# A change to a kernel

A Trainium2 kernel in raw Bass for eight cores. Each change is traced through the code before it is run; then its result is given, and at the end why.

## The inputs

From the reference program:

~~~python
kernel_name = 'mk_seq_postln_d1_jaxref_1024_7bf56a'
~~~

The reference program's inputs, by name, type and shape, before any split over the cores:

~~~text
L0_attn_h: float32 [8, 4096, 1024]
L0_attn_W_dkv: float32 [1024, 128]
L0_attn_b_dkv: float32 [128]
L0_attn_W_dq: float32 [1024, 128]
L0_attn_b_dq: float32 [128]
L0_attn_W_uk: float32 [128, 768]
L0_attn_b_uk: float32 [768]
L0_attn_W_uv: float32 [128, 1024]
L0_attn_b_uv: float32 [1024]
L0_attn_W_uq: float32 [128, 768]
L0_attn_b_uq: float32 [768]
L0_attn_W_qr: float32 [128, 256]
L0_attn_b_qr: float32 [256]
L0_attn_W_kr: float32 [1024, 256]
L0_attn_b_kr: float32 [256]
L0_attn_W_o: float32 [1024, 1024]
L0_attn_b_o: float32 [1024]
L0_ffn_kernel: float32 [1024, 1024]
L0_ffn_bias: float32 [1024]
L0_ffn_a: float32 [1024, 16]
L0_ffn_b: float32 [16, 1024]
~~~

## The kernel

This version passes the check below. Parts that the changes do not touch are left out, as marked.

~~~python
import numpy as np
import ml_dtypes
import concourse.bass as bass
import concourse.mybir as mybir
from concourse.bass_utils import run_bass_kernel_spmd
from contextlib import ExitStack
F32 = mybir.dt.float32
BF16 = mybir.dt.bfloat16
AF = mybir.ActivationFunctionType
ALU = mybir.AluOpType
AX = mybir.AxisListType
bfdt = ml_dtypes.bfloat16
D = 1024
H = 16
NP = H // 2
RANK = 16
MAGIC = 12582912.0
def _host_layout(inp, S):
# ... lines 19 to 54 left out
    cosT = np.zeros((128, S), f32)
    sinT = np.zeros((128, S), f32)
# ... lines 57 to 61 left out
    def rows(W):
        n = W.shape[1]
        return W.reshape(8, 128, n).transpose(1, 0, 2).reshape(128, 8 * n)
    small = np.concatenate(
        [np.asarray(inp["L0_attn_b_dkv"], f32).reshape(128, 1),
# ... lines 67 to 72 stand in the diff
        ident=np.eye(128, dtype=f32).astype(bfdt),
        b_uv=np.asarray(inp["L0_attn_b_uv"], f32).reshape(1, 1024),
        b_o=np.asarray(inp["L0_attn_b_o"], f32).reshape(1, 1024),
        b_ffn=np.asarray(inp["L0_ffn_bias"], f32).reshape(1, 1024),
        Wdkv_l=rows(np.asarray(inp["L0_attn_W_dkv"], f32)),
        Wdq_l=rows(np.asarray(inp["L0_attn_W_dq"], f32)),
# ... lines 79 to 85 stand in the diff
    "ld_ht0", "ld_ht1", "ld_ht2", "ld_ht3", "ld_tabk0", "ld_tabk1", "ld_h0", "ld_tabq", "st_cq0", "st_cq1",
    "st_rk0", "st_rk1",
    "ld_krot0", "ld_krot1", "ld_cq", "st_rqa", "st_rqc",
    "ld_qr0", "ld_qr1", "ld_qr2", "ld_qr3", "ld_qr4", "ld_qr5", "ld_qr6", "ld_qr7",
    "ld_rec", "st_wo", "st_wf", "ld_wj0", "ld_wj1", "st_max", "ld_max",
    "ld_wo0", "ld_wo1", "ld_wo2", "ld_wo3", "ld_wf0", "ld_wf1", "ld_wf2", "ld_wf3", "ld_wfk",
    "ld_x0", "ld_x1", "st_x0", "st_x1", "st_out0", "st_out1",
# ... lines 93 to 102 stand in the diff
    NKC = S // 128
    NSP = S // 512
    NPAIR = NQT * NP
    NG = NPAIR * NKC
    TU = NP * NKC
    LAST = NQT - 1
    nc = bass.Bass("TRN2", target_bir_lowering=False)
    dr = {}
    def din(name, shape, dt=F32):
        dr[name] = nc.dram_tensor(name, list(shape), dt, kind="ExternalInput").ap()
    din("h", (S, D))
    din("hG", (NSP, 128, 4096))
    din("Wdkv_l", (128, 1024))
    din("Wdq_l", (128, 1024))
    din("Wq_cat", (128, 1024))
    din("Wk_cat", (128, 1024))
    din("Wqr_jm", (128, 256))
    din("Wkr_l", (128, 2048))
# ... lines 121 to 127 stand in the diff
    din("ident", (128, 128), BF16)
    din("small", (128, 6 + 2 * NP))
    din("b_uv", (1, 1024))
    din("b_o", (1, 1024))
    din("b_ffn", (1, 1024))
    out_d = nc.dram_tensor("out", [S, D], F32, kind="ExternalOutput").ap()
    def scratch(name, shape, dt):
        return nc.dram_tensor(name, list(shape), dt, kind="Internal").ap()
# ... lines 136 to 142 left out
    sbt = nc.alloc_sbuf_tensor
    Ksb = sbt("Ksb", [128, NP * S], BF16)
    Vsb = sbt("Vsb", [128, NKC * 1024], BF16)
    Qsb = sbt("Qsb", [128, NP * 512], BF16)
    Psb = sbt("Psb", [128, 4096], BF16)
    osb = sbt("osb", [128, 2 * NP * 512], BF16)
    wbuf = sbt("wbuf", [128, 8192], BF16)
    X = sbt("X", [128, 2048], F32)
# ... lines 151 to 157 stand in the diff
    ident_sb = sbt("ident_sb", [128, 128], BF16)
    ones_sb = sbt("ones_sb", [128, 32], BF16)
    cq_sb = sbt("cq_sb", [128, 512], BF16)
    cos_sb = sbt("cos_sb", [128, 512], BF16)
    sin_sb = sbt("sin_sb", [128, 512], BF16)
    qra = sbt("qra", [128, 512], BF16)
    qrs = sbt("qrs", [128, 512], BF16)
# ... lines 165 to 171 stand in the diff
    bqr_sb, bkr_sb = small_sb[:, 2 + 2 * NP:4 + 2 * NP], small_sb[:, 4 + 2 * NP:6 + 2 * NP]
    eps_sb = sbt("eps_sb", [128, 1], F32)
    bns = sbt("bns", [128, 12], F32)
    mv = sbt("mv", [128, 2], F32)
    vare = sbt("vare", [128, 1], F32)
    half_sb = sbt("half_sb", [128, 1], F32)
    rstd = sbt("rstd", [128, 1], F32)
    gmax = sbt("gmax", [128, 9], F32)
    scl = sbt("scl", [128, 3], F32)
    wjs = sbt("wjs", [128, 4 * 32], F32)
    assert nc.sbuf_bytes_remaining >= 0
    PS = nc.alloc_psum_tensor("PS", [128, 4096], F32)
    PSb = PS.ap().bitcast(BF16)
    def bank(b):
        return PS[:, 512 * b:512 * (b + 1)]
    def Xh(n, half):
        return X[:, 1024 * (n % 2) + 512 * half:1024 * (n % 2) + 512 * (half + 1)]
    def Xt(n):
        return X[:, 1024 * (n % 2):1024 * (n % 2 + 1)]
# ... lines 191 to 193 left out
    def osb_tok(qt, sub, c):
        o = 4096 * (qt % 2) + 512 * c + 128 * sub
        return osb[:, o:o + 128]
# ... lines 197 to 205 left out
    cqst = (x1b[:, 0:512], x1b[:, 512:1024])
# ... lines 207 to 209 left out
    kra = (Vsb[:, v_last:v_last + 512], rbcb[:, 0:512])
    krc = (Vsb[:, v_last + 512:v_last + 1024], rec.ap().bitcast(BF16))
# ... lines 212 to 215 left out
    def cq_stores(s):
        return s // 2 if s % 2 == 0 else s // 2 + 1
    KsbF = Ksb.ap().bitcast(F32)
# ... lines 219 to 225 stand in the diff
             for k in ((0, 2) if NSP > 4 else (0, 2, 4))][:10]
    q0_steps = [("qr", 0, 0), ("qr", 0, 1)] + [("qp", 0, p) for p in range(NP)]
    events = []
    def at(tile, t, st):
        events.append((tile * 256 + t, len(events), st))
    when_q7 = 4
    for T in range(NQT):
# ... lines 233 to 244 stand in the diff
            for k in range(2):
                seq.append((106, ("qr", nx, k)))
            seq.append((112, ("qp", nx, 0)))
            seq.append((112, ("qp", nx, 1)))
        if tail:
            seq.append((114, ("tr", qt, 3)))
        if more:
# ... lines 252 to 271 stand in the diff
            for k in range(5):
                at(T, e + 1 + 2 * k, ("rope", nx, k))
            at(T, e + 13, ("rs", nx))
            for p in range(7):
                at(T, max(when["qp", nx, p] + 1, e + 20), ("qs", nx, p))
# ... lines 277 to 291 stand in the diff
        t = 16 + 7 * j if j < 8 else 96 + 10 * (j - 8)
        at(0, t, ("wj", j))
        at(0, (16 + 7 * (j - 2) if j < 10 else 96 + 10 * (j - 10)) + 2 if j >= 2 else 0.5, ("wl", j))
    at(0, 82, ("ws", 0))
    for c in range(4):
        at(0, 12 + 14 * c, ("wo", -1, c))
        at(0, 24 + 14 * c, ("wos", c))
    events.sort()
    bg_at = {}
    misc_no = {}
    n_misc = 0
    for k in range(2):
        misc_no["qr", 0, k] = n_misc
        n_misc += 1
    for p in range(NP):
        misc_no["qp", 0, p] = n_misc
        n_misc += 1
    for tm, _, st in events:
        g = int(tm) // 256 * TU + int((tm % 256) * TU / 256)
# ... lines 311 to 321 stand in the diff
    ep_at = {}
    for P in range(NPAIR):
        for k, off in enumerate((1, 2, 3, 4, 5, 5, 5 + max(1, NKC // 4 - 1))):
            ep_at.setdefault(min((P + 1) * NKC + off, NG), []).append((P, k))
    with ExitStack() as ctx:
        sem = {n: ctx.enter_context(nc.semaphore(n)) for n in SEMS}
# ... lines 328 to 332 left out
        st_cq = (sem["st_cq0"], sem["st_cq1"])
        ld_qr = [sem["ld_qr%d" % p] for p in range(8)]
        ld_wj = (sem["ld_wj0"], sem["ld_wj1"])
        ld_wo = [sem["ld_wo%d" % c] for c in range(4)]
        ld_wf = [sem["ld_wf%d" % c] for c in range(4)]
# ... lines 338 to 342 left out
        def _(sp):
            sp.dma_start(out=small_sb[:, :], in_=dr["small"]).then_inc(sem["ld_small"], 16)
            sp.dma_start(out=ident_sb[:, :], in_=dr["ident"]).then_inc(sem["ld_small"], 16)
# ... lines 346 to 350 left out
            def q_step(st):
                qt, par = st[1], st[1] % 2
                tau = 512 * qt
                if st[0] == "ql":
                    if qt:
                        sp.wait_ge(st_cq[par], 16 * cq_stores(qt))
                        sp.wait_ge(sem["mm_misc"], misc_no["qp", qt - 1, 7] + 1)
# ... lines 358 to 364 left out
                if st[0] == "rs":
                    sp.wait_ge(sem["ev_misc"], misc_no["qr", qt, 1] + 1)
# ... lines 367 to 371 left out
                if st[0] == "qs":
# ... lines 373 to 375 left out
                    sp.wait_ge(sem["ev_misc"], misc_no["qp", qt, p] + 1)
# ... lines 377 to 396 left out
            for s in range(NSP):
# ... lines 398 to 406 left out
                if s:
                    sp.wait_ge(sem["ev_cq"], s + 1)
                    sp.dma_start(out=cq_scr[:, tau:tau + 512], in_=cqst[s % 2]
                                 ).then_inc(st_cq[s % 2], 16)
# ... lines 411 to 423 left out
            def ep_step(P, k):
                if k == 5:
                    sp.wait_ge(sem["rec_done"], 4 * (P + 1))
                    if P:
                        sp.wait_ge(sem["nrm_done"], P)
# ... lines 429 to 435 left out
                                ).then_inc(sem["ld_rec"], 16)
            def tail_step(st):
                if st[0] == "xl":
# ... lines 439 to 445 stand in the diff
                    else:
                        sp.wait_ge(st_out[n % 2], 16 * (2 * ((n - 2) // 8) + (n - 2) % 4 // 2 + 1))
                    if ph == 1:
                        src = dr["h"][512 * qt + 128 * sub:512 * qt + 128 * (sub + 1), :]
# ... lines 450 to 452 left out
                    sp.dma_start(out=Xt(n), in_=src).then_inc(ld_x[n % 2], 16)
                if st[0] == "ap":
                    qt, ph, sub = st[1:]
                    n = ln_no(qt, ph, sub)
                    sp.wait_ge(sem["ln_dve"], 4 * n + 4)
                    if ph == 1:
                        sp.dma_start(out=x1_scr[128 * sub:128 * (sub + 1), :], in_=Xt(n)
                                     ).then_inc(st_x[n % 2], 16)
                    else:
                        sp.dma_start(out=out_d[512 * qt + 128 * sub:512 * qt + 128 * (sub + 1), :],
                                     in_=Xt(n)).then_inc(st_out[n % 2], 16)
                if st[0] == "wos":
                    c = st[1]
                    sp.wait_ge(ld_wo[c], 16)
                    sp.dma_start(out=wo_p[:, 2048 * c:2048 * (c + 1)],
                                 in_=wbuf[:, 2048 * c:2048 * (c + 1)]).then_inc(sem["st_wo"], 16)
# ... lines 469 to 475 stand in the diff
                        sp.wait_ge(sem["mm_kr"], 2 * NSP)
                        sp.wait_ge(sem["mm_cq"], NSP)
                    sp.dma_start(out=Xt(j), in_=dr["W_ffn"][128 * (j % 8):128 * (j % 8 + 1), :]
                                 ).then_inc(ld_wj[j % 2], 16)
                if st[0] == "ws":
                    sp.wait_ge(sem["wscl"], 1)
                    sp.dma_start(out=max_scr[0:1, :], in_=gmax[:, 8:9]).then_inc(sem["st_max"], 16)
# ... lines 483 to 491 stand in the diff
                for P, k in ep_at.get(g, ()):
                    ep_step(P, k)
                for st in bg_at.get(g, ()):
# ... lines 495 to 498 left out
                if g == wfk_at:
                    sp.wait_ge(sem["s_done"], wfk_at)
                    for c in range(4):
                        sp.wait_ge(sem["st_wf"], 128)
                        sp.dma_start(out=wfk[:, 2048 * c:2048 * (c + 1)],
# ... lines 504 to 517 left out
            sp.wait_ge(st_out[0], 16 * 2 * LAST)
            sp.wait_ge(st_out[1], 16 * 2 * LAST)
            sp.wait_ge(sem["st_end"], 16 * 8)
        @block.gpsimd
        def _(gp):
            def load_h(s):
# ... lines 524 to 528 left out
                for k in range(2):
                    gp.dma_start(
                        out=hTb[b][:, 2048 * k:2048 * (k + 1)],
                        in_=dr["hG"][s][:, 2048 * k:2048 * (k + 1)]
                    ).then_inc(sem["ld_h0"] if s == 0 and k == 0 else ld_ht[b], 16)
            gp.dma_start(out=wdkv_sb, in_=dr["Wdkv_l"]).then_inc(sem["ld_wdkv"], 16)
            load_h(0)
            gp.dma_start(out=wkr_sb, in_=dr["Wkr_l"]).then_inc(sem["ld_wkr"], 16)
            gp.dma_start(out=wdq_sb, in_=dr["Wdq_l"]).then_inc(sem["ld_wdq"], 16)
            load_h(1)
            gp.dma_start(out=wk_sb, in_=dr["Wk_cat"]).then_inc(sem["ld_wk"], 16)
            gp.dma_start(out=wuv_sb, in_=dr["W_uv"]).then_inc(sem["ld_wuv"], 16)
            gp.dma_start(out=buv_sb, in_=dr["b_uv"].partition_broadcast(128)
                         ).then_inc(sem["ld_buv"], 16)
            gp.dma_start(out=wq_sb[:, :], in_=dr["Wq_cat"]).then_inc(sem["ld_wq"], 16)
# ... lines 544 to 554 stand in the diff
            gp.wait_ge(sem["rope_k"], 5 * NSP)
            gp.dma_start(out=bo_sb[:, :], in_=dr["b_o"].partition_broadcast(128)
                         ).then_inc(sem["ld_tail"], 16)
            gp.dma_start(out=bf_sb[:, :], in_=dr["b_ffn"].partition_broadcast(128)
                         ).then_inc(sem["ld_tail"], 16)
            def tail_step(st):
                if st[0] == "xl":
                    qt, ph, sub = st[1:]
                    n = ln_no(qt, ph, sub)
                    if n == 0:
                        gp.wait_ge(sem["ld_tail"], 64)
                    gp.wait_ge(ld_x[n % 2], 16 * (n // 2 + 1))
                    gp.tensor_tensor(Xt(n), Xt(n), (bo_sb if ph == 1 else bf_sb)[:, :], op=ALU.add
                                     ).then_inc(sem["bias_in"], 1)
# ... lines 569 to 575 stand in the diff
                    gp.wait_ge(sem["ln_rstd"], 2 * n + 1)
                    gp.tensor_tensor(rstd[:, :], vare[:, :], half_sb[:, :], op=ALU.pow
                                     ).then_inc(sem["ln_rstd"], 1)
                if st[0] == "ap" and st[2] == 1:
                    qt, ph, sub = st[1:]
                    n = ln_no(qt, ph, sub)
                    gp.wait_ge(sem["ln_dve"], 4 * n + 4)
                    if n == 0:
                        gp.wait_ge(sem["st_wf"], 128)
                    elif sub:
                        gp.wait_ge(sem["mm_misc"], misc_no["tr", qt, sub - 1] + 1)
                    else:
                        gp.wait_ge(sem["mm_misc"], misc_no["tr", qt - 1, 3] + 1)
                    gp.tensor_copy(x1b[:, :], Xt(n)).then_inc(sem["x1b_done"], 1)
                if st[0] == "wo":
                    qt, c = st[1:]
                    if qt < 0:
                        gp.wait_ge(sem["mm_cq"], NSP)
                        gp.dma_start(
                            out=wbuf[:, 2048 * c:2048 * (c + 1)].rearrange("p (j k) -> p j k", k=1024),
# ... lines 596 to 616 stand in the diff
                gp.tensor_tensor(XE[i], XE[i], bo_sb[:, :], op=ALU.add).then_inc(sem["bias_e"], 1)
            for i in range(4):
                gp.wait_ge(sem["x1_e"], i + 1)
                gp.tensor_tensor(XE[i], XE[i], bf_sb[:, :], op=ALU.add).then_inc(sem["bias_e"], 1)
        @block.tensor
        def _(pe):
            def q_step(st):
                qt = st[1]
                n = misc_no[st]
                out = bank(7) if qt else bank(1)
                if st[0] == "qr":
# ... lines 628 to 633 left out
                    if n:
                        pe.wait_ge(sem["ev_misc"], n)
                    pe.matmul(out, wqr_sb[:, 128 * blk:128 * (blk + 1)], cq_sb[:, :]
                              ).then_inc(sem["mm_misc"], 1)
                if st[0] == "qp":
                    p = st[2]
                    pe.wait_ge(sem["ev_misc"], n)
                    pe.matmul(out, wq_sb[:, 128 * p:128 * (p + 1)], cq_sb[:, :]
                              ).then_inc(sem["mm_misc"], 1)
# ... lines 643 to 656 left out
            def kr_cq_mm(s, n):
# ... lines 658 to 669 left out
                else:
                    if n == 16 and s == 0:
                        pe.wait_ge(sem["ld_wdq"], 16)
                    if n == 16 and s:
                        pe.wait_ge(sem["ev_cq"], s)
                        done = sum(1 for a, _ in q0_at if a <= s)
                        pe.wait_ge(sem["ev_misc"], done)
# ... lines 677 to 680 left out
            def kv_mm(s, k):
# ... lines 682 to 694 left out
                pe.matmul(bank(6 + half), ckv[:, 128 * i:128 * (i + 1)],
                          wuv_sb[:, 512 * half:512 * (half + 1)]).then_inc(sem["mm_v"], 1)
            for s in range(NSP + 1):
                if s < NSP:
                    ckv_mm(s)
                for k in range(8):
# ... lines 701 to 705 left out
                    if s < NSP:
                        for n in range(3 * k, 3 * k + 3):
                            kr_cq_mm(s, n)
# ... lines 709 to 726 stand in the diff
                    pe.wait_ge(sem["ev_misc"], misc_no[st])
                    pe.wait_ge(sem["x1b_done"], 4 * qt + sub + 1)
                    for c in range(8):
# ... lines 730 to 757 stand in the diff
                if g == 0:
                    pe.wait_ge(sem["ev_ckv"], NSP)
                    pe.wait_ge(sem["ev_cq"], NSP)
                    pe.wait_ge(sem["ev_kr"], 2 * NSP)
                    pe.wait_ge(sem["ev_misc"], 10)
# ... lines 763 to 769 left out
                for hh in range(2):
                    rows = slice(64 * hh, 64 * (hh + 1))
# ... lines 772 to 776 left out
            def values(g):
                P, p = g // NKC, (g // NKC) % NP
                b0 = 2048 + 512 * (P % 2)
                first, last = g % NKC == 0, g % NKC == NKC - 2
                if g == 0:
                    pe.wait_ge(sem["ev_kn"], 8 * NSP)
                    pe.wait_ge(sem["ev_v"], 8 * NSP)
                if first and P >= 2:
                    pe.wait_ge(sem["nrm_done"], P - 1)
                for u in (g, g + 1):
                    pe.wait_ge(sem["exp_done"], u + 1)
                    p0 = 1024 * (u % 4)
                    for j in range(4):
                        v0 = 1024 * (u % NKC) + 128 * p + 32 * j
                        pe.matmul(PS[32 * j:32 * (j + 1), b0:b0 + 512], Vsb[:, v0:v0 + 32],
# ... lines 792 to 798 stand in the diff
                    for j in range(4):
                        p0 = 1024 * (u % 4) + 256 * j
                        m = pe.matmul(PS[32 * j:32 * (j + 1), 3072:3328], ones_sb[:, :],
                                      Psb[:, p0:p0 + 256], start=first and u == g,
                                      stop=last and u > g)
                m.then_inc(sem["pv_done"], 2)
            for g in range(NG):
# ... lines 806 to 808 left out
                for st in bg_at.get(g, ()):
                    if st[0] in ("qr", "qp"):
# ... lines 811 to 814 left out
            pe.wait_ge(sem["exp_done"], NG)
            pe.wait_ge(sem["ev_misc"], n_misc)
            for i in range(4):
                for half in range(2):
                    for c in range(8):
                        if i == 0 and half == 0:
                            pe.wait_ge(sem["nrm_done"], NP * LAST + c + 1)
                            if c % 2 == 0:
                                pe.wait_ge(ld_wo[c // 2], 16 * (LAST + 1))
                        m = pe.matmul(bank(2 * i + half), osb_tok(LAST, i, c),
                                      wbuf[:, 1024 * c + 512 * half:1024 * c + 512 * (half + 1)],
                                      start=(c == 0), stop=(c == 7))
                    m.then_inc(sem["mm_oe"], 1)
            def turn(i):
                pe.wait_ge(sem["x1b_e"], i + 1)
                pe.wait_ge(sem["add_e"], 2 * i + 2)
                for c in range(8):
# ... lines 832 to 862 stand in the diff
        def _(act):
            def kr_evac(s, blk):
# ... lines 865 to 867 left out
                act.activation((krc if blk else kra)[s % 2], bank(2 + blk), AF.Identity,
                               bias=bkr_sb[:, blk:blk + 1]).then_inc(sem["ev_kr"], 1)
            for s in range(NSP + 1):
                if s == 0:
                    act.wait_ge(sem["ld_small"], 32)
                if s < NSP:
# ... lines 874 to 876 left out
                    act.activation(ckv_sb[s % 2], bank(0), AF.Identity, bias=bdkv_sb[:, 0:1]
                                   ).then_inc(sem["ev_ckv"], 1)
                for k in range(8):
                    if s:
                        t0 = S * k + 512 * (s - 1)
                        act.wait_ge(sem["mm_kn"], 8 * (s - 1) + k + 1)
                        act.activation(Ksb[:, t0:t0 + 512], bank(4 + k % 2), AF.Identity,
                                       bias=bkc_sb[:, k:k + 1]).then_inc(sem["ev_kn"], 1)
                    if s < NSP and k == 2:
                        kr_evac(s, 0)
                    if s < NSP and k == 5:
                        kr_evac(s, 1)
                if s < NSP:
                    act.wait_ge(sem["mm_cq"], s + 1)
                    if s >= 3:
                        act.wait_ge(st_cq[s % 2], 16 * cq_stores(s - 2))
                    act.activation(cqst[s % 2] if s else cq_sb[:, :], bank(1), AF.Identity,
                                   bias=bdq_sb[:, 0:1]).then_inc(sem["ev_cq"], 1)
            for g in range(NG):
                act.wait_ge(sem["s_done"], g + 1)
# ... lines 897 to 903 stand in the diff
                               PS[:, 1024 * (g % 2):1024 * (g % 2 + 1)],
                               AF.Exp, scale=0.125).then_inc(sem["exp_done"], 1)
            cell = [wjs[:, 32 * i:32 * (i + 1)] for i in range(4)]
            def inv_std(i, ph):
                c0 = 16 * ph
                n = 4 * ph + i
                act.wait_ge(sem["mv_e"], n + 1)
# ... lines 911 to 915 left out
            for i in range(5):
                if i < 4:
                    inv_std(i, 0)
                    act.wait_ge(sem["nb_e"], i + 1)
                    act.activation(x1be[i], XE[i], AF.Identity, bias=cell[i][:, 14:15],
                                   scale=cell[i][:, 15:16]).then_inc(sem["x1b_e"], 1)
                if i >= 1:
                    act.wait_ge(sem["tr_e"], i)
                    act.activation(osb_sub(LAST, i - 1),
                                   PSb[:, 2048 * (i - 1):2048 * (i - 1) + 1024].rearrange(
                                       "p (c t) -> p c t", t=128), AF.Copy
                                   ).then_inc(sem["x1t_e"], 1)
            for i in range(4):
                inv_std(i, 1)
                act.wait_ge(sem["nb_e"], 4 + i + 1)
# ... lines 931 to 936 left out
        def _(dve):
# ... lines 938 to 940 left out
            def rot_mult(a, sw, cos, sin, name, n0):
                dve.wait_ge(sem[name], n0 + 2)
                dve.tensor_tensor(a, a, cos, op=ALU.mult).then_inc(sem[name], 1)
                dve.tensor_tensor(sw, sw, sin, op=ALU.mult).then_inc(sem[name], 1)
            def rot_add(a, sw, name, n0):
                dve.wait_ge(sem[name], n0 + 4)
                dve.tensor_tensor(a, a, sw, op=ALU.add).then_inc(sem[name], 1)
            def q_step(st):
                qt = st[1]
                if st[0] == "qr":
                    blk = st[2]
                    dve.wait_ge(sem["mm_misc"], misc_no[st] + 1)
# ... lines 953 to 956 left out
                    dve.tensor_scalar((qrc if blk else qra)[:, :], bank(7 if qt else 1), bqr_sb[:, blk:blk + 1],
                                      None, op0=ALU.add).then_inc(sem["ev_misc"], 1)
                if st[0] == "rope":
                    k = st[2]
                    if k == 0:
                        dve.wait_ge(sem["ld_tabq"], 32 * (qt + 1))
                        dve.wait_ge(sem["ev_misc"], misc_no["qr", qt, 0] + 1)
# ... lines 964 to 977 left out
                if st[0] == "qp":
                    p = st[2]
                    dve.wait_ge(sem["mm_misc"], misc_no[st] + 1)
                    if qt:
                        dve.wait_ge(sem["s_done"], ((qt - 1) * NP + p + 1) * NKC)
                    dve.tensor_scalar(Qsb[:, 512 * p:512 * (p + 1)], bank(7 if qt else 1), bqc_sb[:, p:p + 1],
                                      None, op0=ALU.add).then_inc(sem["ev_misc"], 1)
            def v_evac(s, k):
# ... lines 986 to 988 left out
                if s == NSP - 1 and k == 0:
                    dve.wait_ge(st_rk[0], 32 * (NSP // 2))
# ... lines 991 to 1015 left out
            def ep_step(P, k):
                qt, p = P // NP, P % NP
                if k == 0:
                    dve.wait_ge(sem["pv_done"], (P + 1) * NKC)
                    if P:
                        dve.wait_ge(sem["ld_rec"], 128 * P)
                    dve.tensor_copy(rec[:, :], PS[:, 3072:3328]).then_inc(sem["den_free"], 1)
                if 1 <= k <= 4:
                    if k == 1:
                        dve.wait_ge(sem["den_free"], P + 1)
                    cols = slice(64 * (k - 1), 64 * k)
                    dve.reciprocal(rec[:, cols], rec[:, cols]).then_inc(sem["rec_done"], 1)
# ... lines 1028 to 1034 stand in the diff
                dve.wait_ge(sem["ln_dve"], 4 * n + half)
                dve.bn_stats(bns[:, 6 * half:6 * (half + 1)], Xh(n, half)).then_inc(sem["ln_dve"], 1)
                if half:
# ... lines 1038 to 1044 stand in the diff
                    dve.wait_ge(sem["mm_misc"], m + 1)
                    dve.wait_ge(sem["bias_in"], n + 1)
                    dve.tensor_tensor(Xh(n, half), bank(7), Xh(n, half), op=ALU.add
                                      ).then_inc(sem["ev_misc"], 1)
                    dve.wait_ge(sem["ev_misc"], m + 1)
                    stats(n, half)
                if st[0] == "ap":
                    n = ln_no(*st[1:])
                    dve.wait_ge(sem["ln_rstd"], 2 * n + 2)
                    dve.tensor_scalar(Xt(n), Xt(n), mv[:, 0:1], rstd[:, 0:1], op0=ALU.subtract,
                                      op1=ALU.mult).then_inc(sem["ln_dve"], 1)
                if st[0] == "tr":
                    qt, sub = st[1:]
                    dve.wait_ge(sem["mm_misc"], misc_no[st] + 1)
# ... lines 1059 to 1070 stand in the diff
                    if j < 8:
                        dve.tensor_reduce(gmax[:, j:j + 1], Xt(j), axis=AX.X, op=ALU.max,
                                          apply_absolute_value=True).then_inc(sem["wj_free"], 1)
                    if j == 7:
                        dve.wait_ge(sem["wj_free"], 8)
                        dve.tensor_reduce(gmax[:, 8:9], gmax[:, 0:8], axis=AX.X, op=ALU.max
                                          ).then_inc(sem["wscl"], 1)
                    if j >= 8:
                        dve.wait_ge(sem["wscl"], 4)
# ... lines 1080 to 1092 stand in the diff
                                      ).then_inc(sem["wscl"], 1)
                    dve.wait_ge(sem["wscl"], 2)
                    dve.tensor_scalar(scl[:, 1:2], scl[:, 0:1], float(np.float32(1.0 / 7.0)), None,
                                      op0=ALU.mult).then_inc(sem["wscl"], 1)
                    dve.wait_ge(sem["wscl"], 3)
                    dve.reciprocal(scl[:, 2:3], scl[:, 1:2]).then_inc(sem["wscl"], 1)
            for g in range(NG + 1):
                for P, k in ep_at.get(g, ()):
                    ep_step(P, k)
                for st in bg_at.get(g, ()):
                    if st[0] in ("qr", "qp", "rope"):
# ... lines 1104 to 1107 left out
            def add_stats(i, ph):
                c0 = 16 * ph
                for half in range(2):
                    n = 8 * ph + 2 * i + half
                    hs = slice(512 * half, 512 * (half + 1))
                    dve.wait_ge(sem["mm_fe" if ph else "mm_oe"], 2 * i + half + 1)
                    dve.wait_ge(sem["bias_e"], 4 * ph + i + 1)
                    dve.tensor_tensor(XE[i][:, hs], bank(2 * i + half), XE[i][:, hs], op=ALU.add
                                      ).then_inc(sem["add_e"], 1)
                    dve.wait_ge(sem["add_e"], add_no[ph, i, half] + 1)
                    dve.bn_stats(cell[i][:, c0 + 6 * half:c0 + 6 * (half + 1)], XE[i][:, hs]
                                 ).then_inc(sem["bn_e"], 1)
                dve.wait_ge(sem["bn_e"], 2 * (4 * ph + i) + 2)
                dve.bn_aggr(cell[i][:, c0 + 12:c0 + 14], cell[i][:, c0:c0 + 12]
                            ).then_inc(sem["mv_e"], 1)
            add_no = {}
            def neg_mean(i, ph):
                c0 = 16 * ph
                n = 4 * ph + i
                dve.wait_ge(sem["lnr_e"], 2 * n + 2)
                dve.wait_ge(sem["mv_e"], n + 1)
                dve.tensor_scalar(cell[i][:, c0 + 14:c0 + 15], cell[i][:, c0 + 12:c0 + 13],
                                  cell[i][:, c0 + 15:c0 + 16], -1.0, op0=ALU.mult, op1=ALU.mult
                                  ).then_inc(sem["nb_e"], 1)
            def norm1(i):
# ... lines 1133 to 1148 stand in the diff
                    for half in range(2):
                        add_no[st[2], st[1], half] = n_add
                        n_add += 1
            for st in order:
                if st[0] == "a":
                    add_stats(st[1], st[2])
                if st[0] == "b":
# ... lines 1156 to 1163 stand in the diff
    B, S, _ = h_all.shape
    const = _host_layout(inputs, S)
    nc = build_program(S)
    shared = {k: np.ascontiguousarray(v) for k, v in const.items()}
    in_maps = []
    for c in range(B):
# ... lines 1170 to 1173 left out
        in_maps.append(m)
    res = run_bass_kernel_spmd(nc, in_maps, core_ids=list(range(B)))
    out = np.stack([np.asarray(r["out"]) for r in res.results], axis=0)
    return out.astype(np.float32)
~~~

## The check

Each version is built for the chip and then run in the instruction-level simulator with its race detector on. The run must end, and the outputs must be finite and agree with the reference within bounds. A version can fail by a data race, a semaphore race, a deadlock, NaN or inf, wrong values, a read of memory that it has not written, or a refusal by the build. The simulator fills memory that was never written with NaN and refuses most reads of bytes that still belong to an earlier tile.

## Change 1, to the kernel above

~~~diff
--- before.py
+++ after.py
@@ -67,6 +67,8 @@
          np.asarray(inp["L0_attn_b_dq"], f32).reshape(128, 1), bq_cat, bk_cat, bqr_jm, bkr_jm], axis=1)
     bpad = np.zeros((128, 1024), f32)
     bpad[0:16] = np.asarray(inp["L0_ffn_b"], f32)
+    apad = np.zeros((128, 1024), f32)
+    apad[0:16] = np.asarray(inp["L0_ffn_a"], f32).T
     return dict(
         Wq_cat=Wq_cat, Wk_cat=Wk_cat, Wqr_jm=Wqr_jm, Wkr_l=rows(Wkr_jm), small=small,
         cosT=cosT.astype(bfdt), sinT=sinT.astype(bfdt), bpad=bpad,
@@ -79,7 +81,7 @@
         W_uv=np.asarray(inp["L0_attn_W_uv"], f32),
         W_o=np.asarray(inp["L0_attn_W_o"], f32),
         W_ffn=np.asarray(inp["L0_ffn_kernel"], f32),
-        a_l=rows(np.asarray(inp["L0_ffn_a"], f32)),
+        a_t=apad,
     )
 SEMS = (
     "ld_small", "ld_buv", "ld_wdkv", "ld_wdq", "ld_wkr", "ld_wk", "ld_wuv", "ld_wq", "ld_tail",
@@ -93,10 +95,10 @@
     "ld_xe0", "ld_xe1", "ld_xe2", "ld_xe3", "st_end",
     "init", "bias_in", "x1b_done", "bias_e",
     "mm_ckv", "mm_cq", "mm_kr", "mm_kn", "mm_v", "s_done", "pv_done", "mm_misc",
-    "mm_oe", "tr_e", "mm_ze", "mm_fe",
+    "mm_oe", "tr_e", "mm_fe",
     "ev_ckv", "ev_cq", "ev_kr", "ev_kn", "exp_done", "ln_rstd", "x1b_e", "x1t_e", "fin_e", "lnr_e",
     "rope_k", "ev_v", "rope_q", "ev_misc", "den_free", "rec_done", "nrm_done", "ln_dve",
-    "wj_free", "wq1", "wqz", "wscl", "add_e", "bn_e", "mv_e", "x1_e", "z_e", "nb_e",
+    "wj_free", "wq1", "wq2", "wscl", "add_e", "bn_e", "mv_e", "x1_e", "nb_e",
 )
 def build_program(S):
     NQT = S // 512
@@ -121,7 +123,7 @@
     din("W_uv", (128, 1024))
     din("W_o", (D, D))
     din("W_ffn", (D, D))
-    din("a_l", (128, 8 * RANK))
+    din("a_t", (128, 1024))
     din("bpad", (128, 1024))
     din("cosT", (128, S), BF16)
     din("sinT", (128, S), BF16)
@@ -151,7 +153,7 @@
     x1b = sbt("x1b", [128, 1024], BF16)
     wq_sb = sbt("wq_sb", [128, 1024], BF16)
     wqr_sb = sbt("wqr_sb", [128, 256], BF16)
-    a_sb = sbt("a_sb", [128, 128], BF16)
+    a_sb = sbt("a_sb", [128, 1024], BF16)
     bpad_sb = sbt("bpad_sb", [128, 1024], BF16)
     bo_sb = sbt("bo_sb", [128, 1024], BF16)
     bf_sb = sbt("bf_sb", [128, 1024], BF16)
@@ -165,7 +167,6 @@
     qrc = sbt("qrc", [128, 512], BF16)
     rec = sbt("rec", [128, 256], F32)
     rbc = sbt("rbc", [128, 512], F32)
-    zb_sb = sbt("zb_sb", [128, 128], BF16)
     small_sb = sbt("small_sb", [128, 6 + 2 * NP], F32)
     bdkv_sb, bdq_sb = small_sb[:, 0:1], small_sb[:, 1:2]
     bqc_sb, bkc_sb = small_sb[:, 2:2 + NP], small_sb[:, 2 + NP:2 + 2 * NP]
@@ -219,7 +220,6 @@
     wfk = Ksb[:, 0:8192]
     XE = [KsbF[:, 4096 + 1024 * i:4096 + 1024 * (i + 1)] for i in range(4)]
     x1be = [Vsb[:, 1024 * i:1024 * (i + 1)] for i in range(4)]
-    zbe = [Vsb[:, 4096 + 128 * i:4096 + 128 * (i + 1)] for i in range(4)]
     wfk_at = LAST * TU + NKC * 8192 // S
     xe_at = LAST * TU + NKC * 16384 // S
     q0_at = [(s, k) for s in range(2 if NSP > 4 else 1, NSP + 1)
@@ -233,12 +233,16 @@
         qt, nx = T - 1, T + 1
         tail, more = T > 0, nx < NQT
         seq = []
+        if T == 0:
+            for c in range(8):
+                for half in range(2):
+                    seq.append((100 + 10 * c + 4 * half, ("ab", 0, c, half)))
         if tail:
             seq.append((when_q7, ("qp", T, 7)))
             for sub in range(4):
                 for half in range(2):
-                    for i in range(4):
-                        seq.append((8, ("o", qt, sub, half, i)))
+                    for c in range(8):
+                        seq.append((8, ("o", qt, sub, half, c)))
                     if sub and half == 0:
                         seq.append((0, ("tr", qt, sub - 1)))
         if more:
@@ -252,20 +256,26 @@
             seq.append((112, ("qp", nx, 2)))
         if tail:
             for sub in range(4):
-                seq.append((122, ("z", qt, sub)))
                 for half in range(2):
-                    for i in range(5):
-                        seq.append((122, ("f", qt, sub, half, i)))
+                    for c in range(8):
+                        seq.append((122, ("f", qt, sub, half, c)))
         if more:
             for p in range(3, 7):
                 seq.append((32 * p + 34, ("qp", nx, p)))
         when = {}
-        t = 0.0
+        if T == 0:
+            seq.sort(key=lambda e: e[0])
+        t, last = 0.0, -2
         for lo, st in seq:
             t = max(t, lo)
-            when[st] = 2 * int(t / 2 + 0.5)
-            at(T, when[st], st)
-            t += 2.8
+            if st[0] in ("o", "f"):
+                slot = max(last if st[-1] else last + 2, 2 * int(t / 2 + 0.5))
+                t += 1.4 if st[0] == "o" else 1.6
+            else:
+                slot = max(last + 2, 2 * int(t / 2 + 0.5))
+                t = slot + 2
+            when[st] = last = slot
+            at(T, slot, st)
         if more:
             at(T, 70.0, ("ql", nx))
             e = when["qr", nx, 1]
@@ -277,15 +287,15 @@
             at(nx, when_q7 + 1, ("qs", nx, 7))
         if tail:
             ap_t = []
-            for ph, kind, i in ((1, "o", 3), (2, "f", 4)):
+            for ph, kind, i in ((1, "o", 7), (2, "f", 7)):
                 for sub in range(4):
                     e = when[kind, qt, sub, 1, i]
                     at(T, e + 2, ("la", qt, ph, sub))
                     at(T, e + 4, ("ap", qt, ph, sub))
                     ap_t.append(e + 4)
             for i in range(4):
-                at(T, when["o", qt, 3, 1, i] + 0.1, ("wf", qt, i))
-                at(T, when["f", qt, 3, 1, i] + 0.1, ("wo", qt, i))
+                at(T, when["o", qt, 3, 1, 2 * i + 1] + 0.1, ("wf", qt, i))
+                at(T, when["f", qt, 3, 1, 2 * i + 1] + 0.1, ("wo", qt, i))
             for n in range(8):
                 at(T, ap_t[n - 2] + 4 if n >= 2 else 1.0 + n, ("xl", qt, 1 + n // 4, n % 4))
     for j in range(16):
@@ -311,11 +321,11 @@
         bg_at.setdefault(min(g, NG - 1), []).append(st)
     for g in sorted(bg_at):
         for st in bg_at[g]:
-            if st[0] in ("qr", "qp", "tr", "z") or (st[0], st[-1]) in (("o", 3), ("f", 4)):
+            if st[0] in ("qr", "qp", "tr", "ab") or st[0] in ("o", "f") and st[-1] == 7:
                 misc_no[st] = n_misc
                 n_misc += 1
     def misc_of(st):
-        last = {"o": 3, "f": 4}
+        last = {"o": 7, "f": 7}
         return misc_no[st[:4] + (last[st[0]],)] if st[0] in last else misc_no[st]
     def ln_no(qt, ph, sub):
         return 8 * qt + 4 * (ph - 1) + sub
@@ -439,7 +449,7 @@
                     qt, ph, sub = st[1:]
                     n = ln_no(qt, ph, sub)
                     if n < 2:
-                        sp.wait_ge(sem["wqz"], 8)
+                        sp.wait_ge(sem["ev_misc"], misc_no["ab", 0, 7, 1] + 1)
                     elif (n - 2) % 8 < 4:
                         sp.wait_ge(st_x[n % 2], 16 * (2 * ((n - 2) // 8) + (n - 2) % 4 // 2 + 1))
                         sp.wait_ge(sem["x1b_done"], 4 * ((n - 2) // 8) + (n - 2) % 4 + 1)
@@ -469,7 +479,7 @@
                 if st[0] == "wl":
                     j = st[1]
                     if j >= 10:
-                        sp.wait_ge(sem["wqz"], j - 9)
+                        sp.wait_ge(sem["ev_misc"], misc_no["ab", 0, j - 10, 1] + 1)
                     elif j >= 2:
                         sp.wait_ge(sem["wj_free"], j - 1)
                     else:
@@ -483,9 +493,9 @@
                     sp.wait_ge(sem["st_max"], 16)
                     sp.dma_start(out=wjs[:, :], in_=max_scr[0:1, :].partition_broadcast(128)
                                  ).then_inc(sem["ld_max"], 16)
-                if st[0] == "wj" and st[1] >= 8:
-                    c = st[1] - 8
-                    sp.wait_ge(sem["wqz"], c + 1)
+                if st[0] == "ab" and st[3]:
+                    c = st[2]
+                    sp.wait_ge(sem["ev_misc"], misc_no["ab", 0, c, 1] + 1)
                     sp.dma_start(out=wf_p[:, 1024 * c:1024 * (c + 1)], in_=x1b[:, :]
                                  ).then_inc(sem["st_wf"], 16)
             for g in range(NG + 1):
@@ -544,11 +554,10 @@
             gp.dma_start(out=wqr_sb[:, :], in_=dr["Wqr_jm"]).then_inc(sem["ld_wq"], 16)
             gp.memset(half_sb[:, :], -0.5).then_inc(sem["init"], 1)
             gp.memset(eps_sb[:, :], 1e-5).then_inc(sem["init"], 1)
-            gp.memset(zb_sb[:, :], 0.0).then_inc(sem["init"], 1)
             gp.memset(ones_sb[:, :], 1.0).then_inc(sem["init"], 1)
             for s in range(2, NSP):
                 load_h(s)
-            gp.dma_start(out=a_sb[:, :], in_=dr["a_l"]).then_inc(sem["ld_tail"], 16)
+            gp.dma_start(out=a_sb[:, :], in_=dr["a_t"]).then_inc(sem["ld_tail"], 16)
             gp.dma_start(out=bpad_sb[:, :], in_=dr["bpad"]).then_inc(sem["ld_tail"], 16)
             for par in range(2):
                 gp.wait_ge(ld_krot[par], 16 * NSP)
@@ -569,7 +578,7 @@
                 if st[0] == "la":
                     n = ln_no(*st[1:])
                     if n == 0:
-                        gp.wait_ge(sem["init"], 4)
+                        gp.wait_ge(sem["init"], 3)
                     gp.wait_ge(sem["ln_dve"], 4 * n + 3)
                     gp.tensor_tensor(vare[:, :], mv[:, 1:2], eps_sb[:, 0:1], op=ALU.add
                                      ).then_inc(sem["ln_rstd"], 1)
@@ -596,21 +605,19 @@
                             in_=dr["W_o"][256 * c:256 * (c + 1), :].rearrange("(j p) k -> p j k", p=128)
                         ).then_inc(ld_wo[c], 16)
                     else:
-                        gp.wait_ge(sem["mm_misc"], misc_no["f", qt, 3, 1, 4] + 1)
+                        gp.wait_ge(sem["mm_misc"], misc_no["f", qt, 3, 1, 7] + 1)
                         gp.dma_start(out=wbuf[:, 2048 * c:2048 * (c + 1)],
                                      in_=wo_p[:, 2048 * c:2048 * (c + 1)]).then_inc(ld_wo[c], 16)
                 if st[0] == "wf":
                     qt, c = st[1:]
                     gp.wait_ge(sem["st_wf"], 128)
                     gp.wait_ge(sem["st_wo"], 64)
-                    gp.wait_ge(sem["mm_misc"], misc_no["o", qt, 3, 1, 3] + 1)
+                    gp.wait_ge(sem["mm_misc"], misc_no["o", qt, 3, 1, 7] + 1)
                     gp.dma_start(out=wbuf[:, 2048 * c:2048 * (c + 1)],
                                  in_=wf_p[:, 2048 * c:2048 * (c + 1)]).then_inc(ld_wf[c], 16)
             for g in range(NG):
                 for st in bg_at.get(g, ()):
                     tail_step(st)
-            gp.wait_ge(sem["pv_done"], NG)
-            gp.memset(Vsb[:, 4096:4608], 0.0).then_inc(sem["init"], 1)
             for i in range(4):
                 gp.wait_ge(ld_xe[i], 16)
                 gp.wait_ge(sem["ld_tail"], 64)
@@ -709,18 +716,17 @@
             def tail_step(st):
                 qt = st[1]
                 if st[0] == "o":
-                    sub, half, c2 = st[2:]
-                    if c2 == 0:
+                    sub, half, c = st[2:]
+                    if c == 0:
                         pe.wait_ge(sem["ev_misc"], misc_of(st))
-                    for c in (2 * c2, 2 * c2 + 1):
-                        if sub == 0 and half == 0:
-                            pe.wait_ge(sem["nrm_done"], NP * qt + c + 1)
-                            if c % 2 == 0:
-                                pe.wait_ge(ld_wo[c2], 16 * (qt + 1))
-                        m = pe.matmul(bank(7), osb_tok(qt, sub, c),
-                                      wbuf[:, 1024 * c + 512 * half:1024 * c + 512 * (half + 1)],
-                                      start=(c == 0), stop=(c == 7))
-                    if c2 == 3:
+                    if sub == 0 and half == 0:
+                        pe.wait_ge(sem["nrm_done"], NP * qt + c + 1)
+                        if c % 2 == 0:
+                            pe.wait_ge(ld_wo[c // 2], 16 * (qt + 1))
+                    m = pe.matmul(bank(7), osb_tok(qt, sub, c),
+                                  wbuf[:, 1024 * c + 512 * half:1024 * c + 512 * (half + 1)],
+                                  start=(c == 0), stop=(c == 7))
+                    if c == 7:
                         m.then_inc(sem["mm_misc"], 1)
                 if st[0] == "tr":
                     sub = st[2]
@@ -730,28 +736,24 @@
                         t = pe.transpose(PSb[:, 7168 + 128 * c:7168 + 128 * (c + 1)],
                                          x1b[:, 128 * c:128 * (c + 1)], ident_sb[:, :])
                     t.then_inc(sem["mm_misc"], 1)
-                if st[0] == "z":
-                    sub = st[2]
+                if st[0] == "ab":
+                    c, half = st[2:]
                     pe.wait_ge(sem["ev_misc"], misc_no[st])
-                    if qt == 0 and sub == 0:
+                    if c == 0 and half == 0:
                         pe.wait_ge(sem["ld_tail"], 64)
-                    for c in range(8):
-                        m = pe.matmul(PS[0:16, 3584:3712], a_sb[:, 16 * c:16 * (c + 1)],
-                                      osb_tok(qt, sub, c), start=(c == 0), stop=(c == 7))
-                    m.then_inc(sem["mm_misc"], 1)
+                    pe.matmul(bank(7), a_sb[:, 128 * c:128 * (c + 1)],
+                              bpad_sb[:, 512 * half:512 * (half + 1)]).then_inc(sem["mm_misc"], 1)
                 if st[0] == "f":
-                    sub, half, c2 = st[2:]
-                    if c2 == 0:
+                    sub, half, c = st[2:]
+                    if c == 0:
                         pe.wait_ge(sem["ev_misc"], misc_of(st))
-                    if sub == 0 and half == 0 and c2 < 4:
-                        pe.wait_ge(ld_wf[c2], 16 * (qt + 1))
-                    for c in range(2 * c2, min(8, 2 * c2 + 2)):
-                        pe.matmul(bank(7), osb_tok(qt, sub, c),
+                    if sub == 0 and half == 0 and c % 2 == 0:
+                        pe.wait_ge(ld_wf[c // 2], 16 * (qt + 1))
+                    m = pe.matmul(bank(7), osb_tok(qt, sub, c),
                                   wbuf[:, 1024 * c + 512 * half:1024 * c + 512 * (half + 1)],
-                                  start=(c == 0), stop=False)
-                    if c2 == 4:
-                        pe.matmul(bank(7), zb_sb[:, :], bpad_sb[:, 512 * half:512 * (half + 1)],
-                                  start=False, stop=True).then_inc(sem["mm_misc"], 1)
+                                  start=(c == 0), stop=(c == 7))
+                    if c == 7:
+                        m.then_inc(sem["mm_misc"], 1)
             def scores(g):
                 qt, p, kc = g // TU, (g // NKC) % NP, g % NKC
                 b0 = 1024 * (g % 2)
@@ -792,7 +794,7 @@
                                   Psb[:, p0 + 512 * (j // 2):p0 + 512 * (j // 2 + 1)],
                                   start=first and u == g, stop=last and u > g)
                 if g == 0:
-                    pe.wait_ge(sem["init"], 4)
+                    pe.wait_ge(sem["init"], 3)
                 if first and P:
                     pe.wait_ge(sem["den_free"], P)
                 for u in (g, g + 1):
@@ -832,31 +834,19 @@
                     t = pe.transpose(PSb[:, 2048 * i + 128 * c:2048 * i + 128 * (c + 1)],
                                      x1be[i][:, 128 * c:128 * (c + 1)], ident_sb[:, :])
                 t.then_inc(sem["tr_e"], 1)
-            def lora(i):
-                b0 = 1024 * i + 512
-                pe.wait_ge(sem["x1t_e"], i + 1)
-                for c in range(8):
-                    m = pe.matmul(PS[0:16, b0:b0 + 128], a_sb[:, 16 * c:16 * (c + 1)],
-                                  osb_tok(LAST, i, c), start=(c == 0), stop=(c == 7))
-                m.then_inc(sem["mm_ze"], 1)
             def ffn(i):
                 if i == 0:
                     pe.wait_ge(sem["ld_wfk"], 64)
+                pe.wait_ge(sem["x1t_e"], i + 1)
                 for half in range(2):
-                    if half:
-                        pe.wait_ge(sem["z_e"], i + 1)
                     for c in range(8):
-                        pe.matmul(bank(2 * i + half), osb_tok(LAST, i, c),
-                                  wfk[:, 1024 * c + 512 * half:1024 * c + 512 * (half + 1)],
-                                  start=(c == 0), stop=False)
-                    if half == 0:
-                        pe.wait_ge(sem["z_e"], i + 1)
-                    pe.matmul(bank(2 * i + half), zbe[i], bpad_sb[:, 512 * half:512 * (half + 1)],
-                              start=False, stop=True).then_inc(sem["mm_fe"], 1)
+                        m = pe.matmul(bank(2 * i + half), osb_tok(LAST, i, c),
+                                      wfk[:, 1024 * c + 512 * half:1024 * c + 512 * (half + 1)],
+                                      start=(c == 0), stop=(c == 7))
+                    m.then_inc(sem["mm_fe"], 1)
             for i in range(5):
                 if i < 4:
                     turn(i)
-                    lora(i)
                 if i >= 1:
                     ffn(i - 1)
         @block.scalar
@@ -897,7 +887,7 @@
                 if g >= 4:
                     act.wait_ge(sem["pv_done"], g - 3)
                 if g == 0:
-                    act.wait_ge(sem["init"], 4)
+                    act.wait_ge(sem["init"], 3)
                 if g == 2:
                     act.wait_ge(sem["ev_v"], 8 * NSP)
                 act.activation(Psb[:, 1024 * (g % 4):1024 * (g % 4 + 1)],
@@ -1028,7 +1018,7 @@
                 if k == 6:
                     dve.wait_ge(sem["ld_rec"], 128 * (P + 1))
                     if qt >= 2 and p == 0:
-                        dve.wait_ge(sem["mm_misc"], misc_no["f", qt - 2, 3, 1, 4] + 1)
+                        dve.wait_ge(sem["mm_misc"], misc_no["f", qt - 2, 3, 1, 7] + 1)
                     dve.tensor_tensor(osb_pair(qt, p), bank(4 + P % 2), rbc[:, :], op=ALU.mult
                                       ).then_inc(sem["nrm_done"], 1)
             def stats(n, half):
@@ -1038,7 +1028,7 @@
                     dve.wait_ge(sem["ln_dve"], 4 * n + 2)
                     dve.bn_aggr(mv[:, :], bns[:, :]).then_inc(sem["ln_dve"], 1)
             def tail_step(st):
-                if (st[0], st[-1]) in (("o", 3), ("f", 4)):
+                if st[0] in ("o", "f") and st[-1] == 7:
                     qt, sub, half = st[1:4]
                     n = ln_no(qt, 1 if st[0] == "o" else 2, sub)
                     m = misc_of(st)
@@ -1059,12 +1049,18 @@
                     dve.tensor_copy(osb_sub(qt, sub),
                                     PSb[:, 7168:8192].rearrange("p (c t) -> p c t", t=128)
                                     ).then_inc(sem["ev_misc"], 1)
-                if st[0] == "z":
-                    qt, sub = st[1:]
+                if st[0] == "ab":
+                    c, half = st[2:]
+                    hs = slice(512 * half, 512 * (half + 1))
                     dve.wait_ge(sem["mm_misc"], misc_no[st] + 1)
-                    if qt == 0 and sub == 0:
-                        dve.wait_ge(sem["init"], 4)
-                    dve.tensor_copy(zb_sb[0:16, :], PS[0:16, 3584:3712]).then_inc(sem["ev_misc"], 1)
+                    dve.wait_ge(sem["wq2"], c + 1)
+                    if c:
+                        dve.wait_ge(sem["st_wf"], 16 * c)
+                    elif half == 0:
+                        dve.wait_ge(st_cq[0], 16 * cq_stores(NSP - 2))
+                        dve.wait_ge(st_cq[1], 16 * cq_stores(NSP - 1))
+                    dve.tensor_tensor(x1b[:, hs], bank(7), Xt(c)[:, hs], op=ALU.add
+                                      ).then_inc(sem["ev_misc"], 1)
                 if st[0] == "wj":
                     j = st[1]
                     dve.wait_ge(ld_wj[j % 2], 16 * (j // 2 + 1))
@@ -1080,13 +1076,8 @@
                         dve.tensor_scalar(Xt(j), Xt(j), scl[:, 2:3], MAGIC, op0=ALU.mult,
                                           op1=ALU.add).then_inc(sem["wq1"], 1)
                         dve.wait_ge(sem["wq1"], j - 7)
-                        if j == 8:
-                            dve.wait_ge(st_cq[0], 16 * cq_stores(NSP - 2))
-                            dve.wait_ge(st_cq[1], 16 * cq_stores(NSP - 1))
-                        else:
-                            dve.wait_ge(sem["st_wf"], 16 * (j - 8))
-                        dve.tensor_scalar(x1b[:, :], Xt(j), MAGIC, scl[:, 1:2], op0=ALU.subtract,
-                                          op1=ALU.mult).then_inc(sem["wqz"], 1)
+                        dve.tensor_scalar(Xt(j), Xt(j), MAGIC, scl[:, 1:2], op0=ALU.subtract,
+                                          op1=ALU.mult).then_inc(sem["wq2"], 1)
                 if st[0] == "ws":
                     dve.wait_ge(sem["ld_max"], 16)
                     dve.tensor_reduce(scl[:, 0:1], wjs[:, :], axis=AX.X, op=ALU.max
@@ -1133,16 +1124,10 @@
                 dve.wait_ge(sem["x1b_e"], i + 1)
                 dve.tensor_scalar(XE[i], XE[i], cell[i][:, 12:13], cell[i][:, 15:16],
                                   op0=ALU.subtract, op1=ALU.mult).then_inc(sem["x1_e"], 1)
-            def z_copy(i):
-                dve.wait_ge(sem["mm_ze"], i + 1)
-                if i == 0:
-                    dve.wait_ge(sem["init"], 5)
-                dve.tensor_copy(zbe[i][0:16, :], PS[0:16, 1024 * i + 512:1024 * i + 640]
-                                ).then_inc(sem["z_e"], 1)
-            order = [("a", 0, 0), ("b", 0, 0), ("a", 1, 0), ("n", 0), ("b", 1, 0), ("z", 0),
+            order = [("a", 0, 0), ("b", 0, 0), ("a", 1, 0), ("n", 0), ("b", 1, 0),
                      ("a", 2, 0), ("n", 1), ("b", 2, 0), ("a", 3, 0), ("n", 2), ("b", 3, 0),
-                     ("z", 1), ("a", 0, 1), ("n", 3), ("b", 0, 1), ("z", 2), ("a", 1, 1), ("b", 1, 1),
-                     ("z", 3), ("a", 2, 1), ("b", 2, 1), ("a", 3, 1), ("b", 3, 1)]
+                     ("a", 0, 1), ("n", 3), ("b", 0, 1), ("a", 1, 1), ("b", 1, 1),
+                     ("a", 2, 1), ("b", 2, 1), ("a", 3, 1), ("b", 3, 1)]
             n_add = 0
             for st in order:
                 if st[0] == "a":
@@ -1156,8 +1141,6 @@
                     neg_mean(st[1], st[2])
                 if st[0] == "n":
                     norm1(st[1])
-                if st[0] == "z":
-                    z_copy(st[1])
     return nc
 def kernel(**inputs):
     h_all = np.asarray(inputs["L0_attn_h"], np.float32)
~~~

### Trace

1. Inventory in diff order.
- Host: `apad` (128x1024, rows 0:16 = `L0_ffn_a.T`) replaces `a_l`; the input is `a_t`.
- SEMS: `mm_ze`, `wqz`, `z_e` go; `wq2` comes.
- SBUF: `a_sb` becomes [128,1024] BF16; `zb_sb` and `zbe` go.
- Schedule: `ab` steps in tile 0; `o` and `f` go one contraction block at a time; `z` goes; slot arithmetic changes.
- SP: `wl`, first `xl` and the `wf_p` stores wait on `ev_misc` of `ab`.
- Pool: one `init` memset fewer, late `Vsb` memset and its `pv_done` wait go.
- PE: `ab` writes bank 7; `f` loses its low-rank matmul; `lora` goes; `ffn` waits `x1t_e`.
- ACT: `init` threshold 3. DVE: `ab` adds bank 7 to `Xt(c)` into `x1b`; `wj` dequantises in place; `z_copy` goes.

2. Arithmetic. PE computes `a_sb[:, 128c:128c+128].T @ bpad_sb[half]`, with K=128 and rows 16..127 zero in both. For c=3 this is a[384:512,:] @ b, the correction to rows 384..511 of `W_ffn`. DVE adds it to dequantised `Xt(c)`, which holds the same rows (`wl` 11 loads j%8 = 3), and `x1b` goes to `wf_p[:, 3072:4096]`. Both FFN paths read the folded weight, so dropping both low-rank matmuls counts the term once. The sum is rounded to bf16 once, where the quantised weight was rounded before.

3. Operands. The Pool DMA casts F32 to BF16, which the Trainium skill's DMA page assigns to GpSimd. PE writes 512 fp32 to bank 7, one bank. The DVE add has one PSUM and one SBUF input, bf16 out in SBUF. All legal.

4. Space. Net growth is 1792 - 256 = 1536 B. `XE` reaches 8192 floats of `Ksb`, so S is at least 2048. With S=4096: K and V 131072; Qsb, Psb, osb, wbuf, X 57344; x1b, wq, wqr 4608; a 2048; bpad, bo, bf 6144; ident, ones 320; six 512-wide BF16 buffers 6144; rec, rbc 3072; small ones 720, or 1024 padded to 32 B. The sum is at most 211776 B. The skill's SBUF page gives 224 - 16, about 208 KiB. It fits by about 1.2 KiB, and with much more at S=2048.

5. Tile 0 slots by hand. ab(0,0)=100, ab(0,1)=104, qr 106 and 108, ab(1,0)=110, qp0..2 = 112, 114, 116, ab(1,1)=118, ab(2,0)=120, ab(2,1)=124, ab(3,0)=130, qp3=132, ab(3,1)=134, then 140, 144, 150, 154, 160, qp4 162, 164, 170, 174. Thus ab(1,1) slips by 4.

6. Does SP block itself? `wl` 10 sits at 98 and waits for ab(0,1) at 104. `wl` 11 at 108 waits for ab(1,1) at 118; its inputs are `wj` 9 (106, loaded by `wl` 9 at 67) and `st_wf` 16 from the store at 104. Both lie ahead of 108 on SP. `wl` 12 is at 118, equal to the c=1 store; events sort by time then insertion and `ab` is inserted first, so the store precedes it and ab(2,0)'s `st_wf` >= 32 can be met. `wl` 13 (128) waits for 134, with the c=2 store at 124; `wl` 15 (148) waits for 154, with the c=4 store at 144. No cycle.

7. Does a blocked SP starve the epilogue? For S=4096 ticks equal g. P=2: SP k=5 at 101, DVE k=6 at 108. SP is released by DVE at 104, ahead of 108. During the hold from 108 to 118, k=5 has already been issued. P=3: k=5 at 133, k=6 at 140; `wl` 13 is released at 134 and `wl` 14 is at 138. For S=2048 (g = tick/2): k=5 at 53 and k=6 at 56, with `wl` 11 at 54; next, k=5 at 69 goes before `wl` 14 at 69 because ep steps come first, and k=6 is at 72. The rotary steps run on DVE at 109..117; tables come from `ql` at 70. Their middle lines are left out.

8. Data order of `ab`. PE waits `ev_misc` >= its number before rewriting bank 7. DVE waits `mm_misc` + 1 and `wq2` >= c+1; `wq2` comes from the in-place op that itself waits `wq1`. For c>0 both halves wait `st_wf` >= 16c, so the previous store has finished reading `x1b`. At c=0 half 0 waits both `st_cq` totals, covering the `cqst` alias of both halves. `wl` 10 overwrites `Xt(0)` only after ab(0,1). Each `st_wf` store is issued after its predecessor completed, so counts do not mix. V's earlier use of bank 7 is closed by `ev_v` at g=0 of `values`. `ld_tail` 64 covers `a_sb` and `bpad_sb`.

9. Split `o` and `f`. Numbers are given only to c=7, and `misc_of` maps every c there. PE starts at c=0 after `ev_misc` and increments at c=7. Slots never decrease within a tile and ties keep insertion order, so no other bank 7 step enters a group. A half of `o` spans about 11 ticks, and tr(sub-1) follows it, later than that sub's `ap` at e+4. o(0,0,7) is near 18, after k=6 of the last head pair at 12. `f` runs 122 to about 225, qp3..6 follow below 256. Pool's `wo` waits for f(3,1,7) from near 214; the last bias load it owes (n=7) was near 181. The `wf` copies sit similarly, after ap of sub 2.

10. `init`: half, eps and ones give 3, and every printed waiter asks 3. The removed late memset carried `pv_done`; `x1be` writes in `Vsb` by ACT still follow `mv_e`, hence `mm_oe`, issued on PE after all value matmuls. The skill says matmuls complete in program order. Nothing reads `Vsb` 4096 onward afterwards.

11. The final block. `turn(i)` waits `add_e` 2i+2, freeing both banks; it transposes into bank 2i. `ffn(i)` waits `x1t_e` i+1, so ACT has read bank 2i and written osb. DVE's a(0,1) waits `mm_fe` 2: PE reaches ffn(0) after turn(1), needing `x1b_e` 2, whose b1 is earlier. ACT then serves `tr_e` 1. b(0,1) needs ACT past `tr_e` 4, so turn(3), ffn(1) and `x1b_e` 4; b3 precedes it. a(1,1) comes after n3, which supplies Pool's `x1_e` 4. No cycle; first `add_e` counts keep order.

12. Forecast: no fault found. The riskiest new access is DVE's write of `x1b` in `ab` against the running `wf_p` store, closed by `dve.wait_ge(sem["st_wf"], 16 * c)`, with the tie at 118 closed by the event insertion order. Residual risk lies in the dispatch lines left out and the thin space margin.

Verdict before the run: it passes the check (chance of passing: 85 in 100).

### Result

The version passed the check.

## Why change 1 passed

A near version deadlocked:

~~~text
DeadlockException: Deadlock detected!
simulate(): machine quiescent with 5 timeline(s) still parked — deadlock:
  Core 0: DVE waits for PL, PL waits for DVE.
  Core 0: DVE is stuck at I-36417 (EventSemaphore, just before kernel.py:1044): ln_rstd (Sem181) is 8 and must be >= 10. PL I-1671 (TensorTensor, kernel.py:583) would add 1, but comes 1 instruction after I-1670, where PL is stuck; 103 more instructions would add to it.
[cut]
~~~

From that version to this one:

~~~diff
--- before.py
+++ after.py
@@ -1029,5 +1029,5 @@
                     dve.bn_aggr(mv[:, :], bns[:, :]).then_inc(sem["ln_dve"], 1)
             def tail_step(st):
-                if (st[0], st[-1]) in (("o", 7), ("f", 8)):
+                if st[0] in ("o", "f") and st[-1] == 7:
                     qt, sub, half = st[1:4]
                     n = ln_no(qt, 1 if st[0] == "o" else 2, sub)
~~~

The riskiest spot is the agreement between the steps that get a number and the steps DVE evacuates. `("f", qt, sub, half, c)` now runs c = 0..7. Numbering, `misc_of` and PE's `if c == 7` all make 7 the closing step. DVE matches them with `if st[0] in ("o", "f") and st[-1] == 7:`, so each `f` half gets its add into `Xh`, one `ev_misc` and its `bn_stats`.

The near version tested `("f", 8)`, which no step carries, so DVE skipped every `f` half while `o` still worked. The message fits. `ln_rstd` is 8, which is two increments for each of n = 0..3, the four `o` norms of the first query tile. DVE waits for 10 = 2·4+2, the `ap` of n = 4, the first `f` norm. The Pool add to `vare` that would raise it follows `gp.wait_ge(sem["ln_dve"], 4 * n + 3)`. That is 19, while `ln_dve` stands at 16 by count, because the skipped `stats` calls would have supplied 17 to 19. I-1670 is not printed, so this is the likely Pool wait. By the code, PE's next `f` half would also lack its `ev_misc` count.

The deciding rule comes from the code: each counted wait needs its increment to be emitted. The message confirms the cycle between DVE and Pool.

The trace in hindsight. The forecast was right. Step 9 came nearest: "Numbers are given only to c=7, and `misc_of` maps every c there", with PE's increment at c=7. It never quoted DVE's own guard, a further place that must name 7 and the one the near version had wrong. Steps 6 and 7 recount correctly: the slots 98, 108 and 118, and the tie that puts the c=1 store before `wl` 12. Step 4's terms add up to its 211776 B, but one term is wrong: the ten small tensors padded to 32 B come to 928 B (96, 32, 64, 32, 32, 32, 32, 64, 32 and 512), not 1024. The sum is then 211680 B, so its "at most" and its conclusion that the kernel fits still hold. Step 7 says its rotary lines are left out, and step 12 leaves dispatch lines and the space margin open. The pass settles that the build has room and that this simulated run ends without deadlock; nothing about the chip was run.

To carry over. When a change renumbers the last step of an accumulation group, check that the numbering, the producer's increment and the consumer's guard all test the same last index. A guard that matches no step silently drops its increments, and the counted waits behind it never end.
